# A change to a kernel

A Trainium2 kernel in raw Bass. Each change is traced through the code before it is run; then its result is given, and at the end why.

## The inputs

From the reference program:

~~~python
kernel_name = 'mk_flamingo_gated_d2_seqx_r4_cd4c29'
~~~

The reference program's inputs, by name, type and shape:

~~~text
x: float32 [1, 2048, 256]
ctx_1024: float32 [1, 1601, 256]
g_xattn: float32 [2]
g_ffn: float32 [2]
L0_xattn_Wq: float32 [256, 256]
L0_xattn_bq: float32 [256]
L0_xattn_Wkv: float32 [256, 512]
L0_xattn_bkv: float32 [512]
L0_xattn_Wo: float32 [256, 256]
L0_xattn_bo: float32 [256]
L0_ffn_weight: float32 [256, 256]
L0_ffn_bias: float32 [256]
L1_xattn_w_q: float32 [256, 1024]
L1_xattn_w_k: float32 [256, 1024]
L1_xattn_w_v: float32 [256, 1024]
L1_xattn_w_o: float32 [1024, 256]
L1_ffn_router_w: float32 [8, 256]
L1_ffn_w1: float32 [8, 256, 512]
L1_ffn_w2: float32 [8, 512, 256]
~~~

## The kernel

This version passes the check below. Parts that the changes do not touch are left out, as marked.

~~~python
from contextlib import ExitStack
import concourse.bass as bass
from concourse import mybir
from concourse.alu_op_type import AluOpType as ALU
F32, F16, BF16, U32 = mybir.dt.float32, mybir.dt.float16, mybir.dt.bfloat16, mybir.dt.uint32
I32 = mybir.dt.int32
ACT = mybir.ActivationFunctionType
AX = mybir.AxisListType
T = 2048
E = 256
C = 1601
H = 16
P = 128
NT = T // P
NB = T // 512
KT = -(-C // P)
KLAST = C - (KT - 1) * P
KC = E // P
NEXP = 8
FF = 512
EPS = 1e-5
REL = C - T
TAB0 = (KT - 1) * P - REL
TABW = TAB0 + C - REL + 8 & ~7
WINW = C + 3 * P
CHUNKS = [(0, 401), (401, 400), (801, 400), (1201, 400)]
NCH = len(CHUNKS)
SMALL = 9 * 16
PR = 13
PIECES = [(0, 6), (6, KT - 1), (KT - 1, KT)]
LAG = 3
ROOT_HALF = 0.70710678
class Layer:
    def __init__(self, n, group, dim, scale):
        self.n = n
        self.group = group
        self.dim = dim
        self.scale = scale
        self.groups = H // group
        self.iters = self.groups * NB
        self.units = KT * group
        self.slot = P // group
        self.chunks = group * 4 * NCH
        self.chunk_units = self.units - (8 if n == 0 else 6)
        self.turn_at = self.units - (6 if n == 0 else 4)
        self.den_at = 8 if n == 0 else 4
        self.wo_at = 26 if n == 0 else 18
        self.loads = 16 * (12 if n == 0 else 7)
        self.adds = (KT - 2) * group
def keys(t):
    return P if t < KT - 1 else KLAST
def flamingo_gated_two_layer_kernel(nc, x, ctx, g_xattn, g_ffn, wq0, bq0, wkv0, bkv0, wo0, bo0, fw, fb,
                                    wq1, wk1, wv1, wo1, router, w1, w2, out):
    L0 = Layer(0, 4, 16, 16 ** -0.5)
    L1 = Layer(1, 2, 64, 64 ** -0.5)
    es = ExitStack()
    with es:
        def sb(name, shape, dt):
            return es.enter_context(nc.sbuf_tensor(name, shape, dt))
        def sem(name):
            return es.enter_context(nc.semaphore(name))
        X = sb("X", [P, NT, E], F32)
        XT = sb("XT", [P, KC, T], F32)
        CT = sb("CT", [P, KC, C + 7], F32)
        KS = sb("KS", [P, 2, 4, KT * P], F16)
        QS = sb("QS", [P, 2, 4, T], F16)
        QM = sb("QM", [P, 2, 4, T], BF16)
        PB = sb("PB", [P, PR, 512], F32)
        WOG = sb("WOG", [P, 2, E], F32)
        TAB = sb("TAB", [P, 3, TABW], F16)
        OO = sb("OO", [P, 2, 512], F32)
        ACC = sb("ACC", [P, 2, 512], F32)
        IDF = sb("IDF", [P, P], F32)
        IDH = sb("IDH", [P, 10, P], F16)
        SEL = sb("SEL", [P, P], F32)
        ONES = sb("ONES", [P, P], F32)
        WQ = sb("WQ", [P, 2, KC, P], F32)
        WK = sb("WK", [P, 2, KC, P], F32)
        MX = sb("MX", [P, 4, 4, NCH], F32)
        MN = sb("MN", [P, 4, 4], F32)
        MS = sb("MS", [P, 4, P], F16)
        SLOPE4 = sb("SLOPE4", [P, H], F32)
        STAT = sb("STAT", [P, NT, 6], F32)
        MV = sb("MV", [P, NT, 2], F32)
        VE = sb("VE", [P, NT], F32)
        SD = sb("SD", [P, NT], F32)
        RS = sb("RS", [P, NT], F32)
        NW = sb("NW", [P, NT], F32)
        GATE = sb("GATE", [P, 4], F32)
        GRAW = sb("GRAW", [P, 4], F32)
        BQ = sb("BQ", [P, KC, 2], F32)
        BK = sb("BK", [P, KC], F32)
        QSC = sb("QSC", [P, KC], F32)
        ROWS = sb("ROWS", [1, 3 * E], F32)
        RT = sb("RT", [P, KC, NEXP], F32)
        TW = sb("TW", [P, 4, NT], F32)
        IOT = sb("IOT", [P, NEXP], F32)
        BANK = [es.enter_context(nc.psum_tensor(f"bank{i}", [P, 512], F32)) for i in range(8)]
        XTf = XT[:, :, :].rearrange("p k t -> p (k t)")
        VG = XTf[:, 0:KT * P].rearrange("p (t c) -> p t c", c=P)
        WIN = XTf[:, KT * P:KT * P + (WINW + 1) // 2].bitcast(F16)
        REC = XTf[:, 3400:3912]
        JUNK = [XTf[:, 2900 + 204 * i:3104 + 204 * i].bitcast(BF16) for i in range(2)]
        Y = PB[:, 0:8, :].rearrange("p a c -> p (a c)").rearrange("p (i e) -> p i e", e=E)
        VST = PB[:, 8:12, :].rearrange("p a c -> p (a c)").rearrange("p (s c) -> p s c", s=2)
        QMf = QM[:, :, :, :].rearrange("p a b c -> p (a b c)")
        CX = QMf.bitcast(F32)[:, 0:KT * E].rearrange("p (i e) -> p i e", e=E)
        STG = QMf.bitcast(F16).rearrange("p (s n c) -> p s n c", s=2, n=4)
        QZ = [QMf.bitcast(F32)[:, i * NT * E:(i + 1) * NT * E].rearrange("p (i e) -> p i e", e=E) for i in range(2)]
        STM = [OO[:, :, :].rearrange("p a c -> p (a c)").bitcast(BF16),
               ACC[:, :, :].rearrange("p a c -> p (a c)").bitcast(BF16)]
        KSf = KS[:, :, :, :].rearrange("p a b c -> p (a b c)").bitcast(F32)
        QSf = QS[:, :, :, :].rearrange("p a b c -> p (a b c)").bitcast(F32)
        FW = KSf[:, 0:KC * E].rearrange("p (i e) -> p i e", e=E)
        FZ = [KSf[:, (1 + i) * KC * E:(2 + i) * KC * E].rearrange("p (i e) -> p i e", e=E) for i in range(2)]
        FWT = KSf[:, 3 * KC * E:4 * KC * E].rearrange("p (k o) -> p k o", k=KC)
        W1S = [KSf[:, i * 1024:(i + 1) * 1024].rearrange("p (k f) -> p k f", k=KC) for i in range(2)]
        W2S = [KSf[:, (2 + i) * 1024:(3 + i) * 1024].rearrange("p (k f) -> p k f", k=4) for i in range(2)]
        HT = [QSf[:, i * 2048:(i + 1) * 2048].rearrange("p (f t) -> p f t", f=4) for i in range(2)]
        WV = QSf[:, 0:KC * 1024].rearrange("p (k f) -> p k f", k=KC)
        TABf = TAB[:, :, :].rearrange("p a c -> p (a c)").bitcast(F32)
        wide = lambda i: TABf[:, i * NT * NEXP:(i + 1) * NT * NEXP].rearrange("p (i e) -> p i e", e=NEXP)
        LG, TOP, TIX = wide(0), wide(1), wide(2).bitcast(U32)
        HOT = [wide(3), wide(4)]
        BS = [wide(5), wide(6)]
        GE = TABf[:, 7 * NT * NEXP:8 * NT * NEXP].rearrange("p (e i) -> p e i", i=NT)
        def scratch(name, shape, dt):
            return nc.dram_tensor(name, shape, dt, kind="Internal").ap()
        QH_D = [scratch("qh0", (E, T), F16), scratch("qh1", (1024, T), F16)]
        QL_D = [scratch("ql0", (E, T), F16), scratch("ql1", (1024, T), F16)]
        QM_D = scratch("qm0", (E, T), BF16)
        KH_D = [scratch("kh0", (E, C), F16), scratch("kh1", (1024, C), F16)]
        KL_D = [scratch("kl0", (E, C), F16), scratch("kl1", (1024, C), F16)]
        V_D = [scratch("v0", (KT * P, 512), F32), scratch("v1", (KT * P, 1024), F32)]
        MBANK = BANK[0:2]
        SBANK = BANK[2:5]
        OBANK = BANK[5]
        EBANK = BANK[6:8]
        x_loaded, ctx_loaded, small_loaded = sem("x_loaded"), sem("ctx_loaded"), sem("small_loaded")
        consts = sem("consts")
        tables = sem("tables")
        gates = sem("gates")
        dve_chain = sem("dve_chain")
        pool_chain = sem("pool_chain")
        stats = sem("stats")
        var_ready = sem("var_ready")
        biases = sem("biases")
        vst_const = sem("vst_const")
        bo_done = sem("bo_done")
        xd_ready = sem("xd_ready")
        sd_ready = sem("sd_ready")
        y_ready = [sem(f"y_ready{i}") for i in range(4)]
        tp_done = [sem(f"tp_done{i}") for i in range(5)]
        tp_evac_a = [sem(f"tp_evac_a{i}") for i in range(5)]
# ... lines 155 to 169 left out
        scored = [sem("scored0"), sem("scored1")]
        exp_done = [sem("exp_done0"), sem("exp_done1")]
        pv_done = [sem("pv_done0"), sem("pv_done1")]
        mx_scored = [sem("mx_scored0"), sem("mx_scored1")]
        mx_reduced = [sem("mx_reduced0"), sem("mx_reduced1")]
        m_neg = [sem("m_neg0"), sem("m_neg1")]
        m_turned = [sem("m_turned0"), sem("m_turned1")]
# ... lines 177 to 185 left out
        fw_loaded, fw_q, fwt_done = sem("fw_loaded"), sem("fw_q"), sem("fwt_done")
        rec_done = [sem("rec_done0"), sem("rec_done1")]
        dve_passed, sp_passed = sem("dve_passed"), sem("sp_passed")
        mn_ready, bo_added, top_done = sem("mn_ready"), sem("bo_added"), sem("top_done")
# ... lines 190 to 194 left out
        def split(n):
            return n // 4, n % 4, (n // 4) % 2
        def ge(eng, s, n, per, off):
            if isinstance(n, int) and n * per + off <= 0:
                return
            eng.wait_ge(s, n * per + off)
        block = es.enter_context(nc.Block())
        @block.sync
        def _(sp):
            def load(dst, src, s):
                sp.dma_start(dst, src).then_inc(s, 16)
            load(CX[:, 0:KT - 1, :], ctx[0, 0:(KT - 1) * P, :].rearrange("(i p) e -> p i e", p=P), ctx_loaded)
            load(CX[0:KLAST, KT - 1, :], ctx[0, (KT - 1) * P:C, :], ctx_loaded)
            load(X[:, :, :], x[0].rearrange("(i p) e -> p i e", p=P), x_loaded)
            def proj_weights(l, m, par, cols):
                wq, wk = (wq0, wkv0) if l == 0 else (wq1, wk1)
                load(WQ[:, par, :, :], wq.rearrange("(k p) n -> p k n", p=P)[:, :, cols], w_loaded[l][par])
                load(WK[:, par, :, :], wk.rearrange("(k p) n -> p k n", p=P)[:, :, cols], w_loaded[l][par])
            def store_slice(l, m, par, rows):
                for s in (hi_done[l], lo_done[l]):
                    ge(sp, s, m, 8, 8)
                for d, n, w in ((QH_D, 0, T), (QL_D, 1, T), (KH_D, 2, C), (KL_D, 3, C)):
                    sp.dma_start(d[l][rows, :], STG[:, par, n, 0:w]).then_inc(st_out[l][par], 16)
            def store_values(l, n, par):
                kr = keys(n)
                ge(sp, v_evac[l], n, 1 + l, 1 + l)
                w = 512 if l == 0 else 1024
                sp.dma_start(V_D[l][n * P:n * P + kr, :], VST[0:kr, par, 0:w]).then_inc(v_out[l][par], 16)
            def load_stacks(l, g, par):
                L = (L0, L1)[l]
# ... lines 225 to 252 left out
            def load_values(l, g):
                L = (L0, L1)[l]
                for i, (t0, t1) in enumerate(PIECES):
                    if not (isinstance(g, int) and g == 0):
                        sp.wait_ge(pv_done[l], (g * NB - 1) * L.units + t1 * L.group)
                        sp.sem_inc(sp_passed, 1)
                    if t1 < KT:
                        v = V_D[l][t0 * P:t1 * P, :].rearrange("(t p) n -> p t n", p=P)
                        load(VG[:, t0:t1, :], v[:, :, bass.ds(g * P, P)], vg_ld[l][i])
                    else:
                        load(VG[0:KLAST, KT - 1, :], V_D[l][t0 * P:C, bass.ds(g * P, P)], vg_ld[l][i])
            def attention_loads(l):
                L = (L0, L1)[l]
# ... lines 266 to 268 left out
                def next_group(g, par):
                    load_values(l, g - 1)
                    sp.wait_ge(wo_done[l], 2 * NB * (g - 1))
                    sp.sem_inc(sp_passed, 1)
                    load_stacks(l, g, par)
# ... lines 274 to 290 left out
            attention_loads(0)
            sp.wait_ge(pv_done[0], L0.iters * L0.units)
            load(FW[:, :, :], fw.rearrange("(i p) e -> p i e", p=P), fw_loaded)
            load(WV[:, :, :], wv1.rearrange("(k p) n -> p k n", p=P), wv_loaded[1])
# ... lines 295 to 309 left out
            attention_loads(1)
            sp.wait_ge(pv_done[1], L1.iters * L1.units)
            sp.wait_ge(x_added[1], 2 * L1.iters)
            def expert(e, par):
                load(W1S[par], w1[e].rearrange("(k p) f -> p k f", p=P) if isinstance(e, int)
                     else w1[bass.ds(e, 1)].rearrange("o (k p) f -> p (o k) f", p=P), w1_ld[par])
                load(W2S[par], w2[e].rearrange("(k p) f -> p k f", p=P) if isinstance(e, int)
                     else w2[bass.ds(e, 1)].rearrange("o (k p) f -> p (o k) f", p=P), w1_ld[par])
# ... lines 318 to 327 left out
        def _(pool):
            links = [0]
            def plink(ins):
                links[0] += 1
                ins.then_inc(pool_chain, 1)
                pool.wait_ge(pool_chain, links[0])
            plink(nc.gpsimd.memset(IDF[:, :], 0.0))
# ... lines 335 to 344 left out
            nc.gpsimd.iota(IOT[:, :], pattern=[[1, NEXP]], base=0, channel_multiplier=0,
                           allow_small_or_imprecise_dtypes=True).then_inc(consts, 1)
            for k in range(KC):
                inv = lambda j: 2.0 ** ((8 * k + j + 1) / 2) / 4
# ... lines 349 to 353 left out
            nc.gpsimd.iota(KSf[:, 0:TABW], pattern=[[1, TABW]], base=-TAB0, channel_multiplier=-1,
                           allow_small_or_imprecise_dtypes=True).then_inc(consts, 1)
            pool.wait_ge(tables, 3)
            nc.gpsimd.memset(KSf[:, :], 0.0).then_inc(cleared, 1)
# ... lines 358 to 363 left out
            nc.gpsimd.memset(KS[64:65, :, :, :], 1.0).then_inc(cleared, 1)
            def window(nt):
                qb = nt % 4
                if not (isinstance(nt, int) and nt == 0):
                    pool.wait_ge(mx_reduced[0], nt * L0.chunks)
                at = (3 - qb) * 256 + (TAB0 - REL - 3 * P - 3 * 512) // 2
                nc.gpsimd.tensor_copy(WIN[:, :].bitcast(I32), TAB[:, 0, :].bitcast(I32)[:, bass.ds(at, (WINW + 1) // 2)]
                                      ).then_inc(win_ready, 1)
# ... lines 372 to 382 left out
            def sums(n):
                for t in range(2, KT):
                    kr = keys(t)
                    for h in range(2):
                        u = 2 * t + h
                        pool.wait_ge(exp_done[1], L1.units * n + u + 1)
                        if t == 2:
                            pool.wait_ge(acc_begun, 2 * n + h + 1)
                        else:
                            pool.wait_ge(p_added, L1.adds * n + 2 * (t - 3) + h + 1)
                        nc.gpsimd.tensor_tensor(out=ACC[0:kr, h, :], in0=ACC[0:kr, h, :], in1=PB[0:kr, u % PR, :],
                                                op=ALU.add).then_inc(p_added, 1)
# ... lines 395 to 398 left out
        def _(act):
            def load(dst, src):
                act.dma_start(dst, src).then_inc(small_loaded, 16)
            load(GRAW[:, 0:2], g_xattn.rearrange("(a n) -> a n", a=1).broadcast_to([P, 2]))
            load(GRAW[:, 2:4], g_ffn.rearrange("(a n) -> a n", a=1).broadcast_to([P, 2]))
# ... lines 404 to 413 left out
            def take_transposes(stage, dst, n, even):
                for j in range(n):
                    if (j % 2 == 0) == even:
                        act.wait_ge(tp_done[stage], j + 1)
                        d, w = dst(j)
                        nc.scalar.activation(d, BANK[j % 4][:, 0:w], ACT.Copy).then_inc(tp_evac_a[stage], 1)
            def ctx_dst(j):
                k, b = j & 1, j >> 1
                w = min(512, C - 512 * b)
                return CT[:, k, 512 * b:512 * b + w], w
            def xt_dst(j):
                k, b = j & 1, j >> 1
                return XT[:, k, 512 * b:512 * b + 512], 512
            def root(stage):
                act.wait_ge(var_ready, stage + 1)
                nc.scalar.activation(SD[:, :], VE[:, :], ACT.Sqrt).then_inc(sd_ready, 1)
            def take_values(l):
                w = E if l == 0 else 512
                for n in range(KT):
                    kr, par = keys(n), n & 1
                    if n >= 2:
                        act.wait_ge(v_out[l][par], 16 * (n // 2))
                    for j in range(1 + l):
                        b = (1 + l) * n + j
                        act.wait_ge(pv_proj[l], b + 1)
                        src = BANK[b % 8][0:kr, 0:w]
                        if l == 0:
                            nc.scalar.activation(VST[0:kr, par, 0:512].rearrange("p (h c) -> p h c", c=32)[:, :, 0:16],
                                                 src.rearrange("p (h c) -> p h c", c=16), ACT.Copy).then_inc(v_evac[l], 1)
                        else:
                            nc.scalar.activation(VST[0:kr, par, 512 * j:512 * j + 512], src, ACT.Copy).then_inc(v_evac[l], 1)
            def high_parts(l, m, par):
                for j in range(8):
# ... lines 447 to 450 left out
                    if l == 0:
                        bias = BQ[:, m, 0:1] if j < 4 else BK[:, m:m + 1]
                        nc.scalar.activation(dst, BANK[j][:, 0:w], ACT.Identity, bias=bias).then_inc(hi_done[l], 1)
                        if j < 4:
                            nc.scalar.activation(STM[m][:, 512 * b:512 * b + 512], BANK[j][:, :], ACT.Identity,
                                                 bias=BQ[:, m, 1:2], scale=QSC[:, m:m + 1]).then_inc(qm_done, 1)
                    else:
                        nc.scalar.activation(dst, BANK[j][:, 0:w], ACT.Copy).then_inc(hi_done[l], 1)
            def m_rows(l, nt):
                L = (L0, L1)[l]
                g, qb, par = split(nt)
                act.wait_ge(m_turned[l], nt + 1)
                for h in range(L.group):
                    slot = h if l == 0 else 2 * h + 1
                    nc.scalar.activation(QS[64:65, par, slot, bass.ds(qb * 512, 512)],
                                         EBANK[1][32 * h:32 * h + 1, :], ACT.Copy).then_inc(m_row[l], 1)
            def attend(l, n, last):
                L = (L0, L1)[l]
                first = isinstance(n, int) and n == 0
                for u in range(L.units):
                    if u == LAG and not first:
                        take_output(l, n - 1)
                    t, h = divmod(u, L.group)
                    kr = keys(t)
                    act.wait_ge(scored[l], L.units * n + u + 1)
                    if not (first and u < PR):
                        act.wait_ge(pv_done[l], L.units * n + u - PR + 1)
                        if l == 1:
                            pt, ph = divmod(u - PR if u >= PR else u - PR + L.units, 2)
                            back = 0 if u >= PR else 1
                            if pt < 2:
                                act.wait_ge(acc_begun, 2 * n + ph + 1 - 2 * back)
                            else:
                                act.wait_ge(p_added, L.adds * n + 2 * (pt - 2) + ph + 1 - L.adds * back)
                    nc.scalar.activation(PB[0:kr, u % PR, :], SBANK[u % 3][0:kr, :], ACT.Exp,
                                         scale=L.scale).then_inc(exp_done[l], 1)
                    if u == L.turn_at + 1 and not last:
                        m_rows(l, n + 1)
            def take_output(l, e):
                act.wait_ge(pv_done[l], (L0, L1)[l].units * (e + 1))
                ge(act, on_done[l], e, 1, 0)
                nc.scalar.activation(OO[:, 0, :], OBANK[:, :], ACT.Copy).then_inc(osb_done[l], 1)
            def attention(l):
                L = (L0, L1)[l]
                m_rows(l, 0)
                attend(l, 0, False)
                with act.Fori(1, L.iters - 1) as n:
                    attend(l, n, False)
                attend(l, L.iters - 1, True)
                take_output(l, L.iters - 1)
            take_transposes(ctx_t, ctx_dst, 8, True)
            root(0)
            take_transposes(0, xt_dst, 8, True)
            act.wait_ge(vst_const, 1)
            take_values(0)
# ... lines 506 to 509 left out
            root(1)
            take_transposes(1, xt_dst, 8, True)
            root(2)
            take_transposes(2, xt_dst, 8, True)
            take_values(1)
            for par in range(2):
# ... lines 516 to 521 left out
            root(3)
            take_transposes(3, xt_dst, 8, True)
            act.wait_ge(e_in, 1)
            nc.scalar.activation(TW[:, 1, :], TW[:, 0, :], ACT.Exp).then_inc(e_out, 1)
            def gelus(e):
                for b in range(4):
                    for f in range(4):
                        i = 4 * b + f
                        act.wait_ge(h_mm, e * 16 + i + 1)
                        if f == 0:
                            ge(act, mo_done, e * 4 + b, 2, -2)
                        nc.scalar.activation(HT[b & 1][:, f, :], BANK[i % 4][:, :], ACT.Gelu).then_inc(h_act, 1)
            gelus(0)
            with act.Fori(1, NEXP) as e:
                gelus(e)
        @block.vector
        def _(dve):
            chain = [0]
            def link(ins):
                chain[0] += 1
                ins.then_inc(dve_chain, 1)
                dve.wait_ge(dve_chain, chain[0])
            def normalise(stage):
# ... lines 545 to 560 left out
            def take_transposes(stage, n, dst):
                for j in range(1, n, 2):
                    dve.wait_ge(tp_done[stage], j + 1)
                    d, w = dst(j)
                    nc.vector.tensor_copy(d, BANK[j % 4][:, 0:w]).then_inc(tp_evac_v[stage], 1)
            def ctx_dst(j):
                k, b = j & 1, j >> 1
                w = min(512, C - 512 * b)
                return CT[:, k, 512 * b:512 * b + w], w
            def xt_dst(j):
                k, b = j & 1, j >> 1
                return XT[:, k, 512 * b:512 * b + 512], 512
            def quantise(src, z0, z1, nt, done):
                n = nt * 8
                s, r = BS[0][:, 0:nt, :], BS[1][:, 0:nt, :]
                blocks = lambda a: a.rearrange("p i (b c) -> p (i b) c", c=32)
                per = lambda a: a.rearrange("p i b -> p (i b)").unsqueeze(2).broadcast_to([P, n, 32])
                link(nc.vector.tensor_reduce(s.rearrange("p i b -> p (i b)"), blocks(src), axis=AX.X, op=ALU.max,
                                             apply_absolute_value=True))
                link(nc.vector.tensor_scalar(s, s, 1.0 / 7.5, 1e-30, ALU.mult, ALU.max))
                link(nc.vector.reciprocal(r, s))
                link(nc.vector.tensor_tensor(blocks(z0), blocks(src), per(r), ALU.mult))
                flat = lambda a: a.rearrange("p i c -> p (i c)")
                link(nc.vector.tensor_scalar(flat(z1).bitcast(U32), flat(z0).bitcast(U32), 0x7F800000, None,
                                             ALU.bitwise_and))
                link(nc.vector.tensor_scalar(flat(z1), flat(z1), 1.0, 1.5 * 2 ** 20, ALU.max, ALU.mult))
                link(nc.vector.tensor_tensor(flat(z0), flat(z0), flat(z1), ALU.add))
                link(nc.vector.tensor_tensor(flat(z0), flat(z0), flat(z1), ALU.subtract))
                nc.vector.tensor_tensor(blocks(src), blocks(z0), per(s), ALU.mult).then_inc(done, 1)
            dve.wait_ge(consts, 7)
            for m in range(9):
# ... lines 592 to 608 left out
            def low_parts(l, m, par):
                for j in range(8):
                    dve.wait_ge(hi_done[l], 8 * m + j + 1)
                    if l == 0 and j < 4:
                        dve.wait_ge(qm_done, 4 * m + j + 1)
                    b = j & 3
                    w = 512 if j < 4 else min(512, C - 512 * b)
                    at = slice(512 * b, 512 * b + w)
                    hi, lo = (STG[:, par, (0 if j < 4 else 2) + i, at] for i in range(2))
                    if l == 0:
                        nc.vector.scalar_tensor_tensor(out=lo, in0=BANK[j][:, 0:w],
                                                       scalar=BQ[:, m, 0:1] if j < 4 else BK[:, m:m + 1], in1=hi,
                                                       op0=ALU.add, op1=ALU.subtract).then_inc(lo_done[l], 1)
                    else:
                        nc.vector.tensor_tensor(lo, BANK[j][:, 0:w], hi, ALU.subtract).then_inc(lo_done[l], 1)
            def chunk_max(l, nt, c):
                L = (L0, L1)[l]
                h, i, ch = c >> 4, (c >> 2) & 3, c & 3
                k0, w = CHUNKS[ch]
                dve.wait_ge(mx_scored[l], L.chunks * nt + c + 1)
                src = MBANK[c & 1][:, 0:w]
                if l == 0:
                    if c == 0:
                        dve.wait_ge(win_ready, nt + 1)
                    dve.sem_inc(dve_passed, 1)
                    at = (3 - i) * P + k0
                    ins = nc.vector.tensor_tensor_reduce(out=JUNK[c & 1][:, 0:w], in0=src, in1=WIN[:, at:at + w], scale=1.0,
                                                         scalar=-3e38, op0=ALU.add, op1=ALU.max,
                                                         accum_out=MX[:, h, i, ch:ch + 1])
                else:
                    ins = nc.vector.tensor_reduce(MX[:, h, i, ch:ch + 1], src, axis=AX.X, op=ALU.max)
                ins.then_inc(mx_reduced[l], 1)
            def negate_max(l, nt):
                L = (L0, L1)[l]
                g, qb, par = split(nt)
                dve.wait_ge(mx_reduced[l], L.chunks * (nt + 1))
                ge(dve, m_turned[l], nt, 1, 0)
                cols = MS[:, :, 0:32 * L.group:32].rearrange("p i h -> p h i")
                mx = MX[:, 0:L.group, :, :]
                if l == 0:
                    nc.vector.tensor_reduce(MN[:, :, :], mx, axis=AX.X, op=ALU.max, negate=True).then_inc(mn_ready, 1)
                    dve.wait_ge(mn_ready, nt + 1)
                    s4 = SLOPE4[:, bass.ds(4 * g, 4)].unsqueeze(2).broadcast_to([P, 4, 4])
                    nc.vector.tensor_tensor(cols, MN[:, :, :], s4, ALU.mult).then_inc(m_neg[l], 1)
                else:
                    nc.vector.tensor_reduce(cols, mx, axis=AX.X, op=ALU.max, negate=True).then_inc(m_neg[l], 1)
            def reciprocal_piece(l, e, i):
                if i == 0:
                    dve.wait_ge(den_done[l], e + 1)
                at = slice(P * i, P * i + P)
                nc.vector.reciprocal(REC[:, at], EBANK[0][:, at]).then_inc(rec_done[l], 1)
            def divide(l, e):
                dve.wait_ge(rec_done[l], 4 * (e + 1))
                dve.wait_ge(osb_done[l], e + 1)
                nc.vector.tensor_tensor(OO[:, 1, :], OO[:, 0, :], REC[:, :], ALU.mult).then_inc(on_done[l], 1)
            def add_heads(l, e, j):
                g, qb, par = split(e)
                dve.wait_ge(wo_done[l], 2 * e + j + 1)
                ge(dve, x_added[l], e, 2, j)
                xs = X[:, :, :].rearrange("p i e -> p (i e)")[:, bass.ds(qb * 1024 + 512 * j, 512)]
                nc.vector.scalar_tensor_tensor(out=xs, in0=EBANK[j][:, :], scalar=GATE[:, l:l + 1], in1=xs,
                                               op0=ALU.mult, op1=ALU.add).then_inc(x_added[l], 1)
            def finish(l, e):
                for i in range(4):
                    reciprocal_piece(l, e, i)
                divide(l, e)
                for j in range(2):
                    add_heads(l, e, j)
            def begin_sum(n, h):
                dve.wait_ge(exp_done[1], L1.units * n + 3 + h)
                if h == 0:
                    ge(dve, den_done[1], n, 1, 0)
                nc.vector.tensor_tensor(ACC[:, h, :], PB[:, h, :], PB[:, 2 + h, :], ALU.add).then_inc(acc_begun, 1)
            def step(l, n, first, last):
                L = (L0, L1)[l]
                den, wo = L.den_at, L.wo_at
                for c in range(L.chunks):
                    if l == 1 and c in (den + 1, den + 2):
                        begin_sum(n, c - den - 1)
                    if not last:
                        chunk_max(l, n + 1, c)
                    if not first:
                        if c in range(den, den + 12, 3):
                            reciprocal_piece(l, n - 1, (c - den) // 3)
                        if c == den + 11:
                            divide(l, n - 1)
                        if c in (wo, wo + 1):
                            add_heads(l, n - 1, c - wo)
                if not last:
                    negate_max(l, n + 1)
            def attention(l):
                L = (L0, L1)[l]
                for c in range(L.chunks):
                    chunk_max(l, 0, c)
                negate_max(l, 0)
                step(l, 0, True, False)
                with dve.Fori(1, L.iters - 1) as n:
                    step(l, n, False, False)
                step(l, L.iters - 1, False, True)
                finish(l, L.iters - 1)
            take_transposes(ctx_t, 8, ctx_dst)
            dve.wait_ge(x_loaded, 16)
            normalise(0)
# ... lines 712 to 714 left out
            dve.wait_ge(y_ready[0], NT)
            nc.vector.scalar_tensor_tensor(out=X[:, :, :], in0=BANK[7][:, 0:E].unsqueeze(1).broadcast_to([P, NT, E]),
                                           scalar=GATE[:, 0:1], in1=X[:, :, :], op0=ALU.mult,
                                           op1=ALU.add).then_inc(bo_added, 1)
# ... lines 719 to 728 left out
            dve.wait_ge(fwt_done, 1)
            nc.vector.tensor_copy(FWT.rearrange("p k o -> p (k o)"), BANK[4][:, :]).then_inc(fwt_evac, 1)
            take_transposes(1, 8, xt_dst)
            for j in range(NT // 2):
                dve.wait_ge(ff_done, j + 1)
                xs = X[:, 2 * j:2 * j + 2, :].rearrange("p i e -> p (i e)")
                nc.vector.scalar_tensor_tensor(out=xs, in0=BANK[j % 8][:, :], scalar=GATE[:, 2:3], in1=xs,
                                               op0=ALU.mult, op1=ALU.add).then_inc(ff_added, 1)
            dve.wait_ge(ff_added, NT // 2)
# ... lines 738 to 747 left out
            dve.wait_ge(lg_done, 1)
            link(nc.vector.tensor_copy(LG[:, :, :].rearrange("p i e -> p (i e)"), BANK[4][:, 0:NT * NEXP]))
            for i in range(NT):
                nc.vector.max(TOP[:, i, :], LG[:, i, :]).then_inc(top_done, 1)
            dve.wait_ge(top_done, NT)
            for i in range(NT):
# ... lines 754 to 770 left out
            def combine(e):
                for b in range(4):
                    for i in range(4):
# ... lines 774 to 781 left out
                        if i % 2:
                            ins.then_inc(mo_added, 1)
            combine(0)
            with dve.Fori(1, NEXP) as e:
                combine(e)
        @block.tensor
        def _(pe):
            mm = nc.tensor.matmul
            def turn(stage, n, fill, first):
                for j in range(n):
                    if j >= 4:
                        pe.wait_ge((tp_evac_a, tp_evac_v)[j % 2][stage], j // 2 - 1)
                    fill(j, BANK[j % 4]).then_inc(tp_done[stage], 1)
            def ctx_bank(j, bank):
                k, b = j & 1, j >> 1
                for i in range(4 * b, min(4 * b + 4, KT)):
                    kr = keys(i)
                    last = nc.tensor.transpose(bank[:, (i & 3) * P:(i & 3) * P + kr], CX[0:kr, i, k * P:k * P + P],
                                               IDF[0:kr, 0:kr])
                return last
            def token_bank(ready):
                def fill(j, bank):
                    k, b = j & 1, j >> 1
                    pe.wait_ge(ready, min(4 * b + 4, ready_all.get(id(ready), NT)))
                    for i in range(4):
                        last = nc.tensor.transpose(bank[:, i * P:i * P + P], Y[:, 4 * b + i, k * P:k * P + P], IDF[:, :])
                    return last
                return fill
            ready_all = {id(xd_ready): 1}
            def turned(stage):
                pe.wait_ge(tp_evac_a[stage], 4)
                pe.wait_ge(tp_evac_v[stage], 4)
            def values(l):
                pe.wait_ge(wv_loaded[l], 16)
                for n in range(KT):
                    kr = keys(n)
                    for j in range(1 + l):
                        b = (1 + l) * n + j
                        if b >= 8:
                            pe.wait_ge(v_evac[l], b - 7)
                        o = BANK[b % 8][0:kr, 0:256 if l == 0 else 512]
                        for k in range(KC):
                            last = mm(o, CT[:, k, n * P:n * P + kr], WV[:, k, 0:256] if l == 0 else WV[:, k, 512 * j:512 * j + 512],
                                      start=k == 0, stop=l == 1 and k == KC - 1)
                        if l == 0:
                            last = mm(o, ONES[0:1, 0:kr], ROWS[0:1, 0:E], start=False, stop=True)
                        last.then_inc(pv_proj[l], 1)
                pe.wait_ge(v_evac[l], (1 + l) * KT)
            def project(l, m, half, par):
                pe.wait_ge(w_loaded[l][par], 32 * (half + 1))
                for j in range(8):
                    if j == 0:
                        for s, c in ((hi_done[l], 8), (lo_done[l], 8)) + (((qm_done, 4),) if l == 0 else ()):
                            ge(pe, s, m, c, 0)
                    b = j & 3
                    w = 512 if j < 4 else min(512, C - 512 * b)
                    for k in range(KC):
                        src = XT if j < 4 else CT
                        last = mm(BANK[j][:, 0:w], (WQ if j < 4 else WK)[:, par, k, :], src[:, k, 512 * b:512 * b + w],
                                  start=k == 0, stop=k == KC - 1)
                    last.then_inc(pj_done[l], 1)
            def chunk(l, nt, c):
                L = (L0, L1)[l]
                g, qb, par = split(nt)
                h, i, ch = c >> 4, (c >> 2) & 3, c & 3
                k0, w = CHUNKS[ch]
                if c == 0:
                    pe.wait_ge(stack_ld[l], L.loads * (g + 1))
                ge(pe, mx_reduced[l], nt, L.chunks, c - 1)
                at = bass.ds(qb * 512 + P * i, P)
                lhs, rhs = (QM[:, par, h, at], KS[:, par, h, k0:k0 + w]) if l == 0 else \
                    (QS[:, par, 2 * h, at], KS[:, par, 2 * h, k0:k0 + w])
                mm(MBANK[c & 1][:, 0:w], lhs, rhs, start=True, stop=True).then_inc(mx_scored[l], 1)
            def turn_maxima(l, nt):
                pe.wait_ge(m_neg[l], nt + 1)
                ge(pe, x_added[l], nt - 1, 2, 0)
                for i in range(4):
                    last = mm(EBANK[1][:, P * i:P * i + P], MS[:, i, :], IDH[:, 9, :], start=True, stop=True)
                last.then_inc(m_turned[l], 1)
            def score(l, n, u):
                L = (L0, L1)[l]
                g, qb, par = split(n)
                t, h = divmod(u, L.group)
                kr = keys(t)
                ge(pe, exp_done[l], n, L.units, max(u - 2, 0))
                if u == 0:
                    pe.wait_ge(m_row[l], L.group * (n + 1))
                o = SBANK[u % 3][0:kr, :]
                kt, qs = slice(t * P, t * P + kr), bass.ds(qb * 512, 512)
                if l == 0:
                    mm(o, KS[:, par, h, kt], QS[:, par, h, qs], start=True, stop=False)
                    m = 2 * g + (h + 1) // 2
                    at = bass.ds(qb * 512 + TAB0 + REL - t * P, 512)
                    for half in ((0,) if h & 1 else (1, 2)):
                        last = mm(o, IDH[:, m, 0:kr], TAB[:, half, at], start=False, stop=half != 1)
                else:
                    mm(o, KS[:, par, 2 * h, kt], QS[:, par, 2 * h, qs], start=True, stop=False)
                    last = mm(o, KS[:, par, 2 * h + 1, kt], QS[:, par, 2 * h + 1, qs], start=False, stop=True)
                last.then_inc(scored[l], 1)
            def weigh(l, n, u):
                L = (L0, L1)[l]
                g, qb, par = split(n)
                t, h = divmod(u, L.group)
                kr = keys(t)
                pe.wait_ge(exp_done[l], L.units * n + u + 1)
                if u == 0:
                    ge(pe, osb_done[l], n, 1, 0)
                for i, (t0, t1) in enumerate(PIECES):
                    if t == t0 and h == 0:
                        pe.wait_ge(vg_ld[l][i], 16 * (g + 1))
                s = slice(L.slot * h, L.slot * h + L.slot)
                mm(OBANK[s, :], VG[0:kr, t, s], PB[0:kr, u % PR, :], start=t == 0, stop=t == KT - 1).then_inc(pv_done[l], 1)
            def denominators(l, e):
                ge(pe, x_added[l], e, 2, 0)
                if l == 0:
                    pe.wait_ge(osb_done[l], e + 1)
                    last = mm(EBANK[0][:, :], SEL[:, :], OO[:, 0, :], start=True, stop=True)
                else:
                    pe.wait_ge(p_added, L1.adds * (e + 1))
                    for h in range(2):
                        last = mm(EBANK[0][64 * h:64 * h + 64, :], ONES[:, 0:64], ACC[:, h, :], start=True, stop=True)
                last.then_inc(den_done[l], 1)
            def output(l, e):
                g, qb, par = split(e)
                pe.wait_ge(on_done[l], e + 1)
                for i in range(4):
                    last = mm(EBANK[i >> 1][:, E * (i & 1):E * (i & 1) + E], OO[:, 1, P * i:P * i + P], WOG[:, par, :],
                              start=True, stop=True)
                    if i & 1:
                        last.then_inc(wo_done[l], 1)
            def step(l, n, first, last):
                L = (L0, L1)[l]
                chunks_at = lambda half: range(min(half * L.chunks // (2 * L.chunk_units), L.chunks),
                                               min((half + 1) * L.chunks // (2 * L.chunk_units), L.chunks))
                def other_work(half):
                    for c in chunks_at(half):
                        if not first and c == L.den_at:
                            denominators(l, n - 1)
                        if not first and c == L.wo_at - 1:
                            output(l, n - 1)
                        if not last:
                            chunk(l, n + 1, c)
                for u in range(L.units):
                    score(l, n, u)
                    other_work(2 * u)
# ... lines 927 to 930 left out
                    elif not first:
                        weigh(l, n - 1, L.units + u - LAG)
                    other_work(2 * u + 1)
            def attention(l):
                L = (L0, L1)[l]
                for c in range(L.chunks):
                    chunk(l, 0, c)
                turn_maxima(l, 0)
                step(l, 0, True, False)
                with pe.Fori(1, L.iters - 1) as n:
                    step(l, n, False, False)
# ... lines 942 to 952 left out
            pe.wait_ge(small_loaded, SMALL)
            mm(BANK[7][:, 0:E], ONES[0:1, :], ROWS[0:1, E:2 * E], start=True, stop=True).then_inc(bo_done, 1)
            pe.wait_ge(bo_added, 1)
            values(0)
# ... lines 957 to 1012 left out
            def down(e, b, par):
                for i in range(4):
                    if i == 0:
                        pe.wait_ge(h_act, e * 16 + 4 * b + 4)
                    if i % 2 == 0:
                        ge(pe, mo_added, e, 8, 2 * b + i // 2 - 3)
                    for f in range(4):
                        last = mm(BANK[4 + (2 * b + i // 2) % 4][:, E * (i & 1):E * (i & 1) + E],
                                  HT[b & 1][:, f, P * i:P * i + P], W2S[par][:, f, :], start=f == 0, stop=f == 3)
                    if i % 2:
                        last.then_inc(mo_done, 1)
# ... lines 1024 to 1028 left out
_INS = ['x', 'ctx_1024', 'g_xattn', 'g_ffn', 'L0_xattn_Wq', 'L0_xattn_bq', 'L0_xattn_Wkv', 'L0_xattn_bkv',
        'L0_xattn_Wo', 'L0_xattn_bo', 'L0_ffn_weight', 'L0_ffn_bias', 'L1_xattn_w_q', 'L1_xattn_w_k',
        'L1_xattn_w_v', 'L1_xattn_w_o', 'L1_ffn_router_w', 'L1_ffn_w1', 'L1_ffn_w2']
def kernel(**inputs):
# ... lines 1033 to 1037 left out
    for name in _INS:
        a = np.ascontiguousarray(inputs[name])
        arrays[f"in_{name}"] = a
        args.append(nc.dram_tensor(f"in_{name}", a.shape, mybir.dt.from_np(a.dtype), kind="ExternalInput").ap())
    out = nc.dram_tensor("out", (1, T, E), F32, kind="ExternalOutput").ap()
# ... lines 1043 to 1046 left out
~~~

## The check

Each version is built for the chip and then run in the instruction-level simulator with its race detector on. The run must end, and the outputs must be finite and agree with the reference within bounds. A version can fail by a data race, a semaphore race, a deadlock, NaN or inf, wrong values, a read of memory that it has not written, or a refusal by the build. The simulator fills memory that was never written with NaN and refuses most reads of bytes that still belong to an earlier tile.

## Change 1, to the kernel above

~~~diff
--- before.py
+++ after.py
@@ -28,6 +28,7 @@
 SMALL = 9 * 16
 PR = 13
 PIECES = [(0, 6), (6, KT - 1), (KT - 1, KT)]
+RECS = 8
 LAG = 3
 ROOT_HALF = 0.70710678
 class Layer:
@@ -44,7 +45,7 @@
         self.chunk_units = self.units - (8 if n == 0 else 6)
         self.turn_at = self.units - (6 if n == 0 else 4)
         self.den_at = 8 if n == 0 else 4
-        self.wo_at = 26 if n == 0 else 18
+        self.wo_at = 30 if n == 0 else 23
         self.loads = 16 * (12 if n == 0 else 7)
         self.adds = (KT - 2) * group
 def keys(t):
@@ -100,7 +101,7 @@
         VG = XTf[:, 0:KT * P].rearrange("p (t c) -> p t c", c=P)
         WIN = XTf[:, KT * P:KT * P + (WINW + 1) // 2].bitcast(F16)
         REC = XTf[:, 3400:3912]
-        JUNK = [XTf[:, 2900 + 204 * i:3104 + 204 * i].bitcast(BF16) for i in range(2)]
+        JUNK = [XTf[:, 2700 + 204 * i:2904 + 204 * i].bitcast(BF16) for i in range(3)]
         Y = PB[:, 0:8, :].rearrange("p a c -> p (a c)").rearrange("p (i e) -> p i e", e=E)
         VST = PB[:, 8:12, :].rearrange("p a c -> p (a c)").rearrange("p (s c) -> p s c", s=2)
         QMf = QM[:, :, :, :].rearrange("p a b c -> p (a b c)")
@@ -132,8 +133,8 @@
         KH_D = [scratch("kh0", (E, C), F16), scratch("kh1", (1024, C), F16)]
         KL_D = [scratch("kl0", (E, C), F16), scratch("kl1", (1024, C), F16)]
         V_D = [scratch("v0", (KT * P, 512), F32), scratch("v1", (KT * P, 1024), F32)]
-        MBANK = BANK[0:2]
-        SBANK = BANK[2:5]
+        MBANK = BANK[0:3]
+        SBANK = BANK[3:5]
         OBANK = BANK[5]
         EBANK = BANK[6:8]
         x_loaded, ctx_loaded, small_loaded = sem("x_loaded"), sem("ctx_loaded"), sem("small_loaded")
@@ -482,7 +483,7 @@
                                 act.wait_ge(acc_begun, 2 * n + ph + 1 - 2 * back)
                             else:
                                 act.wait_ge(p_added, L.adds * n + 2 * (pt - 2) + ph + 1 - L.adds * back)
-                    nc.scalar.activation(PB[0:kr, u % PR, :], SBANK[u % 3][0:kr, :], ACT.Exp,
+                    nc.scalar.activation(PB[0:kr, u % PR, :], SBANK[u % 2][0:kr, :], ACT.Exp,
                                          scale=L.scale).then_inc(exp_done[l], 1)
                     if u == L.turn_at + 1 and not last:
                         m_rows(l, n + 1)
@@ -626,13 +627,13 @@
                 h, i, ch = c >> 4, (c >> 2) & 3, c & 3
                 k0, w = CHUNKS[ch]
                 dve.wait_ge(mx_scored[l], L.chunks * nt + c + 1)
-                src = MBANK[c & 1][:, 0:w]
+                src = MBANK[c % 3][:, 0:w]
                 if l == 0:
                     if c == 0:
                         dve.wait_ge(win_ready, nt + 1)
                     dve.sem_inc(dve_passed, 1)
                     at = (3 - i) * P + k0
-                    ins = nc.vector.tensor_tensor_reduce(out=JUNK[c & 1][:, 0:w], in0=src, in1=WIN[:, at:at + w], scale=1.0,
+                    ins = nc.vector.tensor_tensor_reduce(out=JUNK[c % 3][:, 0:w], in0=src, in1=WIN[:, at:at + w], scale=1.0,
                                                          scalar=-3e38, op0=ALU.add, op1=ALU.max,
                                                          accum_out=MX[:, h, i, ch:ch + 1])
                 else:
@@ -655,10 +656,11 @@
             def reciprocal_piece(l, e, i):
                 if i == 0:
                     dve.wait_ge(den_done[l], e + 1)
-                at = slice(P * i, P * i + P)
+                w = 512 // RECS
+                at = slice(w * i, w * i + w)
                 nc.vector.reciprocal(REC[:, at], EBANK[0][:, at]).then_inc(rec_done[l], 1)
             def divide(l, e):
-                dve.wait_ge(rec_done[l], 4 * (e + 1))
+                dve.wait_ge(rec_done[l], RECS * (e + 1))
                 dve.wait_ge(osb_done[l], e + 1)
                 nc.vector.tensor_tensor(OO[:, 1, :], OO[:, 0, :], REC[:, :], ALU.mult).then_inc(on_done[l], 1)
             def add_heads(l, e, j):
@@ -669,7 +671,7 @@
                 nc.vector.scalar_tensor_tensor(out=xs, in0=EBANK[j][:, :], scalar=GATE[:, l:l + 1], in1=xs,
                                                op0=ALU.mult, op1=ALU.add).then_inc(x_added[l], 1)
             def finish(l, e):
-                for i in range(4):
+                for i in range(RECS):
                     reciprocal_piece(l, e, i)
                 divide(l, e)
                 for j in range(2):
@@ -688,9 +690,9 @@
                     if not last:
                         chunk_max(l, n + 1, c)
                     if not first:
-                        if c in range(den, den + 12, 3):
-                            reciprocal_piece(l, n - 1, (c - den) // 3)
-                        if c == den + 11:
+                        if c in range(den, den + 2 * RECS, 2):
+                            reciprocal_piece(l, n - 1, (c - den) // 2)
+                        if c == den + 2 * RECS - 1:
                             divide(l, n - 1)
                         if c in (wo, wo + 1):
                             add_heads(l, n - 1, c - wo)
@@ -847,11 +849,11 @@
                 k0, w = CHUNKS[ch]
                 if c == 0:
                     pe.wait_ge(stack_ld[l], L.loads * (g + 1))
-                ge(pe, mx_reduced[l], nt, L.chunks, c - 1)
+                ge(pe, mx_reduced[l], nt, L.chunks, max(c - 2, 0))
                 at = bass.ds(qb * 512 + P * i, P)
                 lhs, rhs = (QM[:, par, h, at], KS[:, par, h, k0:k0 + w]) if l == 0 else \
                     (QS[:, par, 2 * h, at], KS[:, par, 2 * h, k0:k0 + w])
-                mm(MBANK[c & 1][:, 0:w], lhs, rhs, start=True, stop=True).then_inc(mx_scored[l], 1)
+                mm(MBANK[c % 3][:, 0:w], lhs, rhs, start=True, stop=True).then_inc(mx_scored[l], 1)
             def turn_maxima(l, nt):
                 pe.wait_ge(m_neg[l], nt + 1)
                 ge(pe, x_added[l], nt - 1, 2, 0)
@@ -863,10 +865,10 @@
                 g, qb, par = split(n)
                 t, h = divmod(u, L.group)
                 kr = keys(t)
-                ge(pe, exp_done[l], n, L.units, max(u - 2, 0))
+                ge(pe, exp_done[l], n, L.units, u - 1)
                 if u == 0:
                     pe.wait_ge(m_row[l], L.group * (n + 1))
-                o = SBANK[u % 3][0:kr, :]
+                o = SBANK[u % 2][0:kr, :]
                 kt, qs = slice(t * P, t * P + kr), bass.ds(qb * 512, 512)
                 if l == 0:
                     mm(o, KS[:, par, h, kt], QS[:, par, h, qs], start=True, stop=False)
~~~

### Trace

1. Hunks in order.
- `RECS = 8` is a new constant.
- `wo_at` goes from 26/18 to 30/23.
- `JUNK` becomes three slices of `XTf` from 2700.
- `MBANK = BANK[0:3]` and `SBANK = BANK[3:5]`, so BANK[2] changes owner.
- The ACT exp reads `SBANK[u % 2]`.
- `chunk_max` uses `MBANK[c % 3]` and `JUNK[c % 3]`.
- `reciprocal_piece` covers 512 // 8 = 64 columns, and `divide` waits for `RECS * (e + 1)` on `rec_done`.
- `finish` runs 8 pieces. `step` on DVE puts pieces at every second c, and the divide at `den + 15`.
- PE `chunk` waits `max(c - 2, 0)` on `mx_reduced` and writes `MBANK[c % 3]`.
- PE `score` waits `u - 1` on `exp_done` and writes `SBANK[u % 2]`.

2. SBUF ranges in fp32 words of `XTf` (4096). KT = 13, so `VG` is 0..1664. WINW = 1985, so `WIN` is 1664..2657. The new JUNK slices are 2700..2904, 2904..3108 and 3108..3312; `REC` is 3400..3912. One slice is 204 words, or 408 bf16, against w of at most 401. None overlap. The output is still bf16 in SBUF at a 4-byte start.

3. Do JUNK writes hit XT while the projection still reads it? `chunk_max` first waits on `mx_scored`, incremented by a chunk matmul issued after the projections. The Trainium skill's TensorE page says matmuls complete in program order, so the projection reads are over. Afterwards, XT words 2048..4096 are rewritten by DVE's own odd transposes (k = 1), and `negate_max` has already waited for all of `mx_reduced`. Layer 1 writes no JUNK.

4. MBANK rotation, layer 0, 64 chunks. With nt = 0, c = 0, 1, 2 write banks 0, 1, 2, and `ge` returns at count 0. c = 3 writes bank 0 and waits for 1: chunk 0 is reduced. c = 30 writes bank 0 and waits for 28: chunks 0..27 are reduced, and 27 was the last in bank 0. c = 63 waits for 61, so chunk 60 is done.
64 % 3 = 1, so does the seam break? The last chunk of a block (63) is in bank 0, and chunk 0 of the next block is in bank 0 too. That chunk waits for 64·nt + 0, meaning every earlier reduction. c = 1 and c = 2 wait for the same. c = 3 waits for 64·nt + 1. In layer 1 there are 32 chunks and 31 % 3 = 1; the same full wait covers the seam. The `max` supplies that.

5. JUNK is rewritten by the same engine three chunks later. Is the older write known to be complete? DVE waits `mx_scored` for chunk c, which PE wrote after observing chunk c - 3 reduced. At the seam it observed all of them. Ordered.

6. The first write of BANK[2] by a chunk is new. Formerly chunk (0, 2) waited for one reduction, and bank 2 was otherwise written by `score` after `m_neg`; both put DVE past `low_parts`. Now c = 2 of nt = 0 has no reduction wait. Could the last projection still be read from bank 2?
PE passed `stack_ld` at c = 0. On SP, `store_slice` waits `8, 8` on both `hi_done` and `lo_done`, which for the last slice means every bank's high and low part is evacuated. `attention_loads` follows those stores in SP's program, as far as the printed order shows. The layer 0 `qm_done` reads touch banks 0..3 as well; DVE's `low_parts` waits `qm_done` `4 * m + j + 1` before each low part of these banks, so `lo_done` implies them. The bodies of `load_stacks` and `attention_loads` are partly left out, but the SP stream position carries this.

7. SBANK rotation. Units are 52 and 26, both even, so parity carries across iterations. u = 0 of n waits n·52 - 1: exps through unit 50 of n - 1 are done, and unit 50 was the last in bank 3. u = 1 waits n·52: unit 51, bank 4. u = 2 waits for one more: unit 0 done. u = 51 waits for 50 more: unit 49 done, the last in bank 4. For n = 0, counts -1 and 0 return early. With the old `max(u - 2, 0)` two banks would have failed, but the wait was moved to match. ACT reads `SBANK[u % 2]` after `scored` u + 1, the same index. PE writes one bank while ACT reads another, so there is no collision.

8. The tighter wait: can it close a cycle? `score(u)` needs exp(u - 2).
- exp(3) follows `take_output(n - 1)`, which needs all weighs of n - 1. These are issued at u = 0, 1, 2 (`L.units + u - LAG`). exp(3) is first needed by `score(5)`.
- Slot reuse needs `pv_done` of unit u - 13, far behind LAG = 3.
- `m_rows` follows exp(47) in layer 0, so exp(48) needs `m_turned`; `score(50)` is the first to need it, and turn_at is 46. In layer 1, exp(24) is needed by `score(26)`, which is already next iteration, with turn_at 22. The call of `turn_maxima` lies in left-out lines; on turn_at there is room of several units.

9. Layer 1 exp(13) needs `acc_begun`, from `begin_sum` at c = 5 on DVE. DVE must pass piece 0 at c = 4, waiting `den_done`. PE issues `denominators` before chunk 4: (half + 1)·32 // 40 > 4 gives half 6, u = 3. It waits `p_added` 22·n (adds = 22) of previous sums, which need only old exps and old `acc_begun`. exp(13) is first needed by `score(15)`. No cycle.

10. Piece schedule. Layer 0: pieces at c = 8, 10, ..., 22, i = 0..7, divide at 23, PE `output` before chunk 29, add_heads at 30 and 31 of 64. Layer 1: pieces at 4, ..., 18, divide at 19, output before chunk 22, add_heads at 23 and 24 of 32. DVE reaches its divide needing only chunks up to 23 or 19, already issued by PE before it waits on `on_done`. Each e gives 8 increments and `divide` waits for 8·(e + 1). Eight pieces of 64 columns cover 512. `finish` adds 8 for the last e.

11. EBANK. PE `output` overwrites EBANK[0] after `on_done`, which follows `rec_done` of all 8 pieces. `denominators` waits `x_added` 2e. `turn_maxima` waits `x_added` 2·(nt - 1), satisfied by add_heads at c = 31 or 24, before `negate_max`. ACT's row read of EBANK[1] precedes `take_output`, then `osb_done`, then `divide`, then `output`. Moving `wo_at` later keeps all of this; SP's `wo_done` wait of 8·(g - 1) is reached in step 4(g - 1), while the new stacks are needed at step 4g - 1.

12. After attention, banks 0..4 serve transposes and the FW turn. `weigh` waits for every exp and `turn_maxima` for every `m_neg`, so both moved bank sets are quiet by then.

13. Weighing. The riskiest new access is chunk (0, 2) into BANK[2], closed by `store_slice`'s `lo_done`/`hi_done` waits ahead of the stack loads. The block seam in MBANK is closed by `max(c - 2, 0)`, the score seam by even unit counts. Left-out attention lines leave a small remainder. The forecast is a pass.

Verdict before the run: it passes the check (chance of passing: 90 in 100).

### Result

The version passed the check.

## Why change 1 passed

A near version failed with a data race:

~~~text
RaceCondition: Single-core race (core 0)
WRITE(XT) without proper synchronization with prior op WRITE(XT) which is DVE instruction #115, but this WRITE is only synchronized with DVE instructions through #114.
Prior Instruction I-2630 : DVE TENSOR_TENSOR_REDUCE_ADD_MAX out=[dt.bfloat16@XT_set+5800:[[8192, 128], [1, 401]], dt.float32@MX_set:[[64, 128], [1, 1]]] in=[dt.float32@bank0_set:[[512, 128], [1, 401]], dt.float16@XT_set+3712:[[8192, 128], [1, 401]], -300000000000000000000000000000000000000, 1] isa_opcode=174 verify=True op_name=TENSOR_TENSOR_REDUCE_ADD_MAX rd1_en=True subdim=0 shape=CustomDveShape.TTSS imm2=0.0 row=1 perf_max=0 stateful=False 
[cut]
~~~

From that version to this one:

~~~diff
--- before.py
+++ after.py
@@ -102,5 +102,5 @@
         WIN = XTf[:, KT * P:KT * P + (WINW + 1) // 2].bitcast(F16)
         REC = XTf[:, 3400:3912]
-        JUNK = [XTf[:, 2900 + 204 * i:3104 + 204 * i].bitcast(BF16) for i in range(2)]
+        JUNK = [XTf[:, 2700 + 204 * i:2904 + 204 * i].bitcast(BF16) for i in range(3)]
         Y = PB[:, 0:8, :].rearrange("p a c -> p (a c)").rearrange("p (i e) -> p i e", e=E)
         VST = PB[:, 8:12, :].rearrange("p a c -> p (a c)").rearrange("p (s c) -> p s c", s=2)
@@ -634,5 +634,5 @@
                     dve.sem_inc(dve_passed, 1)
                     at = (3 - i) * P + k0
-                    ins = nc.vector.tensor_tensor_reduce(out=JUNK[c & 1][:, 0:w], in0=src, in1=WIN[:, at:at + w], scale=1.0,
+                    ins = nc.vector.tensor_tensor_reduce(out=JUNK[c % 3][:, 0:w], in0=src, in1=WIN[:, at:at + w], scale=1.0,
                                                          scalar=-3e38, op0=ALU.add, op1=ALU.max,
                                                          accum_out=MX[:, h, i, ch:ch + 1])
~~~

The easiest break was the scratch output of `chunk_max`. The `ge(pe, mx_reduced[l], nt, L.chunks, max(c - 2, 0))` in PE's `chunk` now lets PE write chunk c once chunk c - 3 is reduced, and inside a block `chunk_max` learns of DVE's own finished `JUNK` writes through `mx_scored` (`negate_max` waits for `mx_reduced` itself, but only at the block's end). So a slice of `JUNK` may be reused after three chunks, not two. `JUNK[c % 3]` over `range(3)` matches that distance.

The near version kept `JUNK[c & 1]` with two slices. The message names the prior op: output at bf16 offset 5800 (word 2900, slice 0), `bank0`, no offset in `MX`, window offset 3712 = 3328 + 384. That is h = 0, i = 0, ch = 0, so chunk 0 of a block. The later op is cut off; it is likely chunk 2 of the first block, whose PE wait is for count 0 and returns at once. DVE is then "only synchronized with DVE instructions through #114", one short of #115.

With three slices, chunk 3 is the first to reuse slice 0, and PE waited for count 1 before it. At a block seam the `max` makes chunks 0, 1 and 2 wait for every earlier reduction.

The rule, that two DVE writes to the same bytes need an observed completion, comes from the message. The Trainium skill measures only the same-engine read-after-write case, so harm from the near version's overlap on a chip is not shown.

The trace in hindsight. Step 5 decided it: "DVE waits `mx_scored` for chunk c, which PE wrote after observing chunk c - 3 reduced" is exactly the distance that three slices need and two lack; step 4 supplied the seam. Recounted and holding: `WIN` ends at 2657, slices of 408 bf16, 28 reductions before chunk 30, parity over 52 and 26 units, half 6 for `denominators`, divides at 23 and 19. Steps 6, 8 and 12 leaned partly on left-out lines (`attention_loads`, `load_stacks`, the call of `turn_maxima`, the end of attention); the pass settles those doubts for the checker. Step 13 ranked BANK[2] above the `JUNK` reuse, which is where the near version failed.

To carry over. When a PSUM rotation is deepened and the producer's wait loosened by one, check every other buffer that relied on the same handshake, scratch outputs included: its slot count must be at least the new reuse distance, also across the block seam, unless another wait or an explicit drain shows the older write complete.
